# Pooled channel attention followed by a four-expert gated feed-forward layer

A Trainium2 kernel in raw Bass, and a series of changes to it. Each change is traced through the code, then its result is given.

The kernel programs each engine's queue by hand and orders the engines with counting semaphores. A layer norm, a pooled attention block and a second layer norm, which runs on into the feed-forward part, come first; `ln_vector` on the vector engine and `normalise` on the scalar engine write normalised tiles into `xnT`, which the tensor engine transposes and `take` copies out of PSUM. The feed-forward part then walks six chunks of 384 tokens in six pairs of hidden tiles: `first_product` fills banks 0-3, `gelu` reads them, and `second_product` runs two pairs later into banks 4 and 5, one expert at a time. Gates are spread through banks 6 and 7, `output` multiplies them into `yg`, and the sums are accumulated into `xs` and stored chunk by chunk. The first two chunks are unrolled with extra work between their pairs, and the other four run in a `Fori` loop.

## The inputs

The reference program's inputs, by name, type and shape:

~~~text
x: float32 [1, 96, 48, 48]
L0_conv_w_qkv: float32 [288, 96]
L0_conv_b_qkv: float32 [288]
L0_conv_w_dw: float32 [288, 1, 3, 3]
L0_conv_b_dw: float32 [288]
L0_conv_w_proj: float32 [96, 96]
L0_conv_b_proj: float32 [96]
L0_conv_temperature: float32 [8, 1, 1]
L0_conv_a1: float32 [1]
L0_conv_a2: float32 [1]
L0_conv_a3: float32 [1]
L0_conv_a4: float32 [1]
L0_ffn_gate_w: float32 [96, 4]
L0_ffn_gate_b: float32 [4]
L0_ffn_w1: float32 [4, 96, 384]
L0_ffn_b1: float32 [4, 384]
L0_ffn_w2: float32 [4, 384, 96]
L0_ffn_b2: float32 [4, 96]
~~~

## The kernel

This version passes the check below. Parts that the changes do not touch are left out, as marked.

~~~python
import concourse.bass as bass
from concourse import mybir
from contextlib import ExitStack
F32 = mybir.dt.float32
F32R = mybir.dt.float32r
BF16 = mybir.dt.bfloat16
I32 = mybir.dt.int32
ALU = mybir.AluOpType
ACT = mybir.ActivationFunctionType
AX = mybir.AxisListType
C = 96
IMG = 48
TOK = IMG * IMG
POOL = IMG // 2
PIX = POOL * POOL
PAD = POOL + 2
HEADS = 8
DH = C // HEADS
KEEP = (DH // 2, DH * 2 // 3, DH * 3 // 4, DH * 4 // 5)
E = 4
HID = 4 * C
HT = HID // 128
NH = E * HT
CH = 384
NCH = TOK // CH
TPC = CH // 128
NT = TOK // 128
HALF = NCH // 2
NPAIR = NH // 2
LAG = 2
IDLE = (29, 6, 0, 0, 14, 0, 4, 0)
TURNS_IN_FIRST = ((1, 2), (3,), (4, 5), (), (), ())
IDLE_CHUNKS = ((0, 0, 0, 0, 0, 0), (0, 0, 0, 0, 0, 0))
IDLE_SCORES = (0,1,0,1,0,0)
IDLE_TURN = ((0,3,3,0,0,0),(0,2,2,2,0,0))
SECOND_CHUNK = {3: ((0, 0), (0, 1)), 4: ((0, 2), (0, 3)), 5: ((1, 0), (1, 1))}
HIGH_BY_SCALAR = ((1,), (0, 2), (0, 2, 4))
KEPT = 6
TURN_GATES_AT = 2
LN_GROUPS = ((0, 3, 6), (0, 1, 3, 6))
BY_SCALAR = (1, 4)
QKV_BANKS = (0, 1, 2, 3, 6, 7)
TURN_AT = 4
HB = 3
BANK = 512
TB = PIX // C
HP = PIX // 2
P_QKV = 0
P_PROJ = P_QKV + 3 * C
P_GATE = P_PROJ + C
P_DW = P_GATE + E
P_SPLIT = P_DW + 27
P_BDW = P_SPLIT
P_BPROJ = P_BDW + 3
P_TEMP = P_BPROJ + 1
P_A = P_TEMP + 1
P_B2 = P_A + 4
P_END = P_B2 + E
K_ID = 0
K_BLK = K_ID + 128
K_TRI = K_BLK + C
K_TRIE = K_TRI + DH * DH
K_END = K_TRIE + E * E
QKV_ORDER = [(g, c) for half in range(2) for g in (2, 1, 0) for c in range(half * HALF, (half + 1) * HALF)]
def finished(q):
    return tuple(e for e in range(E) if (HT * e + HT - 1) // 2 == q)
def gated_now(c, p):
    if is_chunk(c, 0):
        return ()
    if is_chunk(c, 1):
        return SECOND_CHUNK.get(p, ())
    if p < LAG:
        return tuple((c - 1, e) for e in finished(p - LAG + NPAIR))
    return tuple((c, e) for e in finished(p - LAG))
def is_kept(c, e):
    return isinstance(c, int) and c * E + e < KEPT
def high_by_scalar(c, p):
    if is_chunk(c, 0):
        return p in HIGH_BY_SCALAR[0]
    return p in HIGH_BY_SCALAR[1 if is_chunk(c, 1) else 2]
def hi_count(c, p):
    each = [NPAIR - len(done) for done in HIGH_BY_SCALAR]
    now = p + 1 - sum(high_by_scalar(c, q) for q in range(p + 1))
    if is_chunk(c, 0):
        return now
    if is_chunk(c, 1):
        return each[0] + now
    return each[0] + each[1] + (c - 2) * each[2] + now
def is_chunk(c, n):
    return isinstance(c, int) and c == n
def build(nc, x, xt, par, b1, w1, w2, const, sel, out):
    ctx = ExitStack()
    with ctx:
        def sb(name, shape, dt=F32):
            return ctx.enter_context(nc.sbuf_tensor(name, shape, dt))
        def sem(name):
            return ctx.enter_context(nc.semaphore(name))
        psum = ctx.enter_context(nc.psum_tensor("psum", [128, 8 * BANK], F32))
        def bank(b, rows=C, cols=BANK, at=0):
            return psum[0:rows, b * BANK + at:b * BANK + at + cols]
# ... lines 101 to 172 left out
        gparts = sb("gparts", [128, NT * 3 * E], BF16)
        gateT = sb("gateT", [128, TOK], BF16)
        gb = sb("gb", [C, E * CH])
        hf = sb("hf", [128, 2 * 2 * CH])
        h_hi = sb("h_hi", [128, HB * 2 * CH], F32R)
        h_lo = sb("h_lo", [128, HB * 2 * CH], F32R)
        y0 = sb("y0", [C, KEPT * CH])
        yg = sb("yg", [C, E * CH])
        x_in = sem("x_in")
        xt_in = [sem(f"xt_in{i}") for i in range(2)]
        sel_in = sem("sel_in")
        par_in, cst_in, w1_in, w2_in = sem("par_in"), sem("cst_in"), sem("w1_in"), sem("w2_in")
        ones_set = sem("ones_set")
# ... lines 186 to 193 left out
        dve_chain = sem("dve_chain")
        ln = [{n: sem(f"ln{i}_{n}") for n in
               ("stats", "rstd", "by_vector", "by_scalar", "turned", "hi", "lo")} for i in range(2)]
        x2T_done = sem("x2T_done")
# ... lines 198 to 220 left out
        def padded(g):
            return pooled[:, g * PAD * PAD:(g + 1) * PAD * PAD].rearrange("p (a b) -> p a b", b=PAD)
        def tap(g, t, r0=0, rows=POOL):
            dy, dx = divmod(t, 3)
            return padded(g)[:, r0 + dy:r0 + dy + rows, dx:dx + POOL]
        def by_tile(t):
            return t[:, :].rearrange("p (t e) -> p t e", e=E)
        def per_expert(t):
            return t[:, :].unsqueeze(2).broadcast_to([128, NT, E])
        def grid(ap):
            return ap.rearrange("p (a b) -> p a b", b=POOL)
        def turn_bank(i, c):
            if i == 0:
                return 4 + c % 2
            return 2 + c if c else 0
        def v_buffer(t):
            ap, at = (vprod, t - 7) if t >= 7 else (xnT, t - 4) if t >= 4 else (xT, t - 1)
            return ap[0:C, at * PIX:(at + 1) * PIX]
        def tap_of(t, ap, b):
            dy, dx = divmod(t, 3)
            r = b * POOL // 2 + dy
            return ap[:, :].rearrange("p (a b) -> p a b", b=PAD)[:, r:r + POOL // 2, dx:dx + POOL]
        def x2_views(b, y):
            xv = xs[:, b * TOK // 2:(b + 1) * TOK // 2].rearrange("p (a y b x) -> p y a b x", y=2, b=POOL, x=2)
            return xv[:, y], grid(pr[:, b * HP:(b + 1) * HP]).unsqueeze(3).broadcast_to([C, POOL // 2, POOL, 2])
        def cols(ap, c, n=CH):
            return ap[:, bass.ds(c * n, n)]
        @block.sync
        def _(sp):
            hw = NT // 2 * C
            sp.dma_start(xT[:, 0:hw], xt[:, 0:hw]).then_inc(xt_in[0], 16)
            sp.dma_start(pars[:, :], par).then_inc(par_in, 16)
            sp.dma_start(w1s[0:C, :].rearrange("p (e h) -> p e h", e=E),
                         w1.rearrange("e d h -> d e h")).then_inc(w1_in, 16)
            sp.dma_start(w1s[C:C + 1, :], b1).then_inc(w1_in, 16)
            sp.dma_start(w2s[:, :].rearrange("p (j d) -> p j d", d=C),
                         w2.rearrange("e (t p) d -> p (e t) d", p=128)).then_inc(w2_in, 16)
            with sp.Fori(0, NCH) as c:
                sp.wait_ge(acc_done, c * E + E)
                sp.dma_start(out[:, bass.ds(c * CH, CH)], cols(xs, c)).then_inc(out_done, 16)
            sp.wait_ge(out_done, 16 * NCH)
        @block.gpsimd
        def _(pool):
            def low(dst, src, hi, done):
                return pool.tensor_tensor(dst, src, hi.bitcast(F32), ALU.subtract).then_inc(done, 1)
            def split_gates():
                pool.wait_ge(ginv_done, 1)
                pool.tensor_tensor(by_tile(gate), by_tile(gate), per_expert(ginv), ALU.mult).then_inc(gchain, 1)
                part = gparts[:, :].rearrange("p (t k e) -> p t k e", k=3, e=E)
                pool.wait_ge(gchain, 1)
                pool.tensor_copy(part[:, :, 0], by_tile(gate)).then_inc(gchain, 1)
                pool.wait_ge(gchain, 2)
                pool.tensor_tensor(by_tile(gs), by_tile(gate), part[:, :, 0], ALU.subtract).then_inc(gchain, 1)
                pool.wait_ge(gchain, 3)
                pool.tensor_copy(part[:, :, 1], by_tile(gs)).then_inc(gchain, 1)
                pool.wait_ge(gchain, 4)
                pool.tensor_tensor(part[:, :, 2], by_tile(gs), part[:, :, 1], ALU.subtract).then_inc(gparts_done, 1)
# ... lines 278 to 287 left out
            def low_diagonal(t):
                w = P_DW + 9 + t
                pool.tensor_scalar(diag_lo[:, t * C:(t + 1) * C], ident[0:C, 0:C],
                                   par_lo[0:C, w:w + 1].bitcast(F32), None, ALU.mult).then_inc(diag_set, 1)
            for t in range(5):
                low_diagonal(t)
            for c in range(NCH):
                pool.wait_ge(ln[0]["hi"], c + 1)
                low(cols(xn_lo, c)[0:C], cols(xn, c), cols(xn_hi, c)[0:C], ln[0]["lo"])
            for t in range(5, 9):
# ... lines 298 to 300 left out
            for t in range(1, 9):
                pool.wait_ge(vprod_done, t + 1)
                if t >= 2:
                    pool.wait_ge(v_ready, t - 1)
                pool.tensor_tensor(vc[:, :], vc[:, :], v_buffer(t), ALU.add).then_inc(v_ready, 1)
            pool.wait_ge(w_split, 2)
            low(w1_lo[:, :], w1s[:, :], w1_hi[:, :], w_split)
            pool.wait_ge(w_split, 3)
            low(w2_lo[:, :], w2s[:, :], w2_hi[:, :], w_split)
            pool.wait_ge(w_split, 4)
            pool.wait_ge(gate_split, 1)
            low(gate_r[:, E:2 * E], pars[:, P_GATE:P_GATE + E], gate_r[:, 0:E], gate_split)
            pool.wait_ge(gate_split, 2)
            pool.wait_ge(x_in, 16)
            pool.wait_ge(proj_ready, 2)
            for y in range(2):
                xv, pv = x2_views(1, y)
                pool.tensor_tensor(xv, xv, pv, ALU.add).then_inc(x2_ready[1], 1)
            pool.wait_ge(x2_ready[1], 2)
            pool.memset(gateT[:, :].bitcast(F32), 0.0).then_inc(ones_set, 1)
# ... lines 321 to 325 left out
            pool.wait_ge(sel_set, 2)
            for c in range(NCH):
                pool.wait_ge(ln[1]["hi"], c + 1)
                low(cols(xn_lo, c)[0:C], cols(xn, c), cols(xn_hi, c)[0:C], ln[1]["lo"])
            pool.wait_ge(ln[1]["lo"], NCH)
            split_gates()
            for c in range(NCH):
                for e in range(E if c < NCH - 1 else E - 1):
                    pool.wait_ge(y_gated, c * E + e + 1)
                    if e:
                        pool.wait_ge(acc_done, c * E + e)
                    pool.tensor_tensor(cols(xs, c), cols(xs, c), cols(yg, e), ALU.add).then_inc(acc_done, 1)
        @block.scalar
        def _(act):
# ... lines 340 to 342 left out
            act.dma_start(sels[:, :], sel).then_inc(sel_in, 16)
            act.dma_start(xs[:, :], x).then_inc(x_in, 16)
            act.wait_ge(cst_in, 16)
            act.activation(ident_b[:, :], ident, ACT.Copy).then_inc(ident_set, 1)
            act.wait_ge(par_in, 16)
            act.activation(par_hi[:, :], pars[:, 0:P_SPLIT], ACT.Copy).then_inc(par_split, 1)
            act.activation(gate_r[:, 0:E], pars[:, P_GATE:P_GATE + E], ACT.Copy).then_inc(gate_split, 1)
            for t in range(9):
                w = P_DW + 9 + t
                act.activation(diag_hi[:, t * C:(t + 1) * C], ident[0:C, 0:C], ACT.Copy,
                               scale=pars[0:C, w:w + 1]).then_inc(diag_set, 1)
            def normalise(i, c, src):
                act.wait_ge(ln[i]["rstd"], sum(c >= d for d in LN_GROUPS[i]))
                for k in range(c * TPC, (c + 1) * TPC):
                    act.activation(xnT[:, k * C:(k + 1) * C], src(k), ACT.Identity, scale=seed[:, k:k + 1],
                                   bias=nmr[:, k:k + 1]).then_inc(ln[i]["by_scalar"], 1)
            def take(i, c):
                act.wait_ge(ln[i]["turned"], c + 1)
                act.activation(cols(xn_hi, c)[0:C], bank(turn_bank(i, c), cols=CH), ACT.Copy)
                act.activation(cols(xn, c), bank(turn_bank(i, c), cols=CH), ACT.Copy).then_inc(ln[i]["hi"], 1)
            for half in range(2):
                normalise(0, BY_SCALAR[half], lambda k: xT[:, k * C:(k + 1) * C])
# ... lines 365 to 370 left out
            def v_product(t):
                w = pars[0:C, P_DW + 18 + t:P_DW + 19 + t]
                if t == 0:
                    act.activation(grid(vc[:, :]), tap(2, t), ACT.Identity, scale=w,
                                   bias=pars[0:C, P_BDW + 2:P_BDW + 3]).then_inc(vprod_done, 1)
                else:
                    act.activation(grid(v_buffer(t)), tap(2, t), ACT.Copy, scale=w).then_inc(vprod_done, 1)
# ... lines 378 to 384 left out
            for b in range(2):
                act.wait_ge(kconv_done, b + 1)
                act.activation(qkc[:, PIX + b * HP:PIX + (b + 1) * HP], bank(2 + b, cols=HP), ACT.Identity,
                               bias=pars[0:C, P_BDW + 1:P_BDW + 2]).then_inc(k_ready, 1)
            act.wait_ge(k_ready, 2)
            act.activation(sqj[:, :], qkc[:, PIX:], ACT.Square, accum_out=ssq[:, 1:2]).then_inc(ssq_done, 1)
# ... lines 391 to 395 left out
            act.wait_ge(nmax_done, 1)
            act.activation(ex[:, :], sc[:, :], ACT.Exp, bias=nmax[:, 0:1]).then_inc(exp_done, 1)
            for b in range(2):
                act.wait_ge(av_done, b + 1)
                act.activation(go[:, b * HP:(b + 1) * HP], bank(6 + b, cols=HP), ACT.Gelu).then_inc(gelu_o, 1)
            for b in range(2):
                act.wait_ge(proj_done, b + 1)
                act.activation(pr[:, b * HP:(b + 1) * HP], bank(b, cols=HP), ACT.Identity,
                               bias=pars[0:C, P_BPROJ:P_BPROJ + 1]).then_inc(proj_ready, 1)
            x2_tile = lambda k: bank(2 + k // TPC, 128, C, at=k % TPC * C)
            take(1, 0)
            normalise(1, BY_SCALAR[0], x2_tile)
            def gelu(c, p):
                act.wait_ge(l1_done, c * NPAIR + p + 1)
                if not (is_chunk(c, 0) and p < 2):
                    act.wait_ge(h_split, c * NPAIR + p - 1)
                src = psum[:, (p % 2) * 2 * BANK:(p % 2 + 1) * 2 * BANK].rearrange(
                    "p (j n) -> p j n", n=BANK)[:, :, 0:CH]
                if high_by_scalar(c, p):
                    if not (is_chunk(c, 0) and p < HB):
                        act.wait_ge(l2_done, 2 * (c * NPAIR + p - HB + 1))
                    act.activation(cols(h_hi, p % HB, 2 * CH).rearrange("p (j n) -> p j n", n=CH), src, ACT.Gelu)
                act.activation(cols(hf, p % 2, 2 * CH).rearrange("p (j n) -> p j n", n=CH), src,
                               ACT.Gelu).then_inc(gelu_done, 1)
            def gates(c, e):
                act.wait_ge(gb_done, c * E + e + 1)
                if not is_chunk(c, 0):
                    act.wait_ge(y_gated, (c - 1) * E + e + 1)
                act.activation(cols(gb, e), bank(6 + e % 2, cols=CH), ACT.Copy).then_inc(gb_copied, 1)
            def take_gates(b):
                act.wait_ge(gT_done, b + 1)
                act.activation(gateT[0:3 * E, b * 768:(b + 1) * 768],
                               psum[0:3 * E, (6 + b % 2) * BANK:(6 + b % 2) * BANK + 384].bitcast(BF16),
                               ACT.Copy).then_inc(gT_copied, 1)
            def keep_outputs(c, q):
                for e in finished(q):
                    if c * E + e < KEPT:
                        act.wait_ge(l2_done, c * NH + (e + 1) * HT)
                        act.activation(cols(y0, c * E + e), bank(4 + e % 2, cols=CH), ACT.Identity,
                                       bias=pars[0:C, P_B2 + e:P_B2 + e + 1]).then_inc(y0_done, 1)
            def chunk(c):
                for p in range(NPAIR):
                    gelu(c, p)
                    if is_chunk(c, 0):
                        if p == 1:
                            normalise(1, BY_SCALAR[1], x2_tile)
                        for d in TURNS_IN_FIRST[p]:
                            take(1, d)
                        if p == 4:
                            act.wait_ge(gscore_done, NCH)
                            act.activation(g8[:, :], bank(7, 128, NT * 2 * E), ACT.Copy).then_inc(gscore_copied, 1)
                        if p >= LAG:
                            keep_outputs(c, p - LAG)
                        if p == 4:
                            act.wait_ge(gsub_done, 1)
                            act.activation(ge[:, :], gs[:, :], ACT.Exp).then_inc(gexp_done, 1)
                    if is_chunk(c, 1):
                        if p < LAG:
                            keep_outputs(0, p - LAG + NPAIR)
                        else:
                            keep_outputs(1, p - LAG)
                        if p == TURN_GATES_AT:
                            act.wait_ge(ones_set, 2)
                            take_gates(0)
                            take_gates(1)
                        if p == TURN_GATES_AT + 1:
                            take_gates(2)
                    for d, e in gated_now(c, p):
                        gates(d, e)
            chunk(0)
            chunk(1)
            with act.Fori(2, NCH) as c:
                chunk(c)
            for q in range(NPAIR - LAG, NPAIR):
                for e in finished(q):
                    gates(NCH - 1, e)
        @block.vector
        def _(dve):
            chain = [0]
            def link(ins, meanwhile=None):
                chain[0] += 1
                ins.then_inc(dve_chain, 1)
                if meanwhile:
                    meanwhile()
                dve.wait_ge(dve_chain, chain[0])
            def rsqrt(y, v, nh, t, u, meanwhile=None):
                dve.tensor_scalar(nh, v, -0.5, None, ALU.mult)
                link(dve.tensor_scalar(y.bitcast(I32), v.bitcast(I32), -0.5, 1597463007.0, ALU.mult, ALU.add),
                     meanwhile)
                link(dve.tensor_tensor(t, y, y, ALU.mult), meanwhile)
                link(dve.tensor_tensor(t, t, nh, ALU.mult), meanwhile)
                dve.scalar_tensor_tensor(y, t, 1.5, y, ALU.add, ALU.mult)
                link(dve.scalar_tensor_tensor(u, t, 1.5, t, ALU.add, ALU.mult), meanwhile)
                link(dve.scalar_tensor_tensor(t, t, 1.5, u, ALU.add, ALU.mult), meanwhile)
                link(dve.scalar_tensor_tensor(y, t, 1.5, y, ALU.add, ALU.mult), meanwhile)
                link(dve.tensor_tensor(t, y, y, ALU.mult), meanwhile)
                link(dve.tensor_tensor(t, t, nh, ALU.mult), meanwhile)
                return dve.scalar_tensor_tensor(y, t, 1.5, y, ALU.add, ALU.mult)
            def ln_vector(i, eps, src, ready):
                done = ln[i]["stats"]
                urgent = i
                moments = mv[:, :].rearrange("p (t k) -> p t k", k=2)
                groups = [range(c * TPC, d * TPC) for c, d in zip(LN_GROUPS[i], LN_GROUPS[i][1:])]
                def statistics(k):
                    ready(k)
                    dve.bn_stats(stats[:, k * 6:(k + 1) * 6], src(k)).then_inc(done, 1)
                def normalise(k):
                    dve.tensor_scalar(xnT[:, k * C:(k + 1) * C], src(k), mv[:, 2 * k:2 * k + 1],
                                      seed[:, k:k + 1], ALU.subtract, ALU.mult).then_inc(ln[i]["by_vector"], 1)
                def by_vector(tiles):
                    return [(normalise, k) for k in tiles if k // TPC not in BY_SCALAR]
                for k in groups[0]:
                    statistics(k)
                for n, tiles in enumerate(groups):
                    z = slice(tiles[0], tiles[-1] + 1)
                    for k in tiles:
                        dve.wait_ge(done, k + 1)
                        ins = dve.bn_aggr(mv[:, 2 * k:2 * k + 2], stats[:, k * 6:(k + 1) * 6])
                    others = iter((by_vector(groups[n - 1]) if n > urgent else []) +
                                  ([(statistics, k) for k in groups[n + 1]] if n + 1 < len(groups) else []))
                    def meanwhile():
                        for work, k in others:
                            work(k)
                            break
                    link(ins, meanwhile)
                    link(dve.tensor_scalar(var[:, z], moments[:, z, 1], eps, None, ALU.add))
                    link(rsqrt(seed[:, z], var[:, z], nhalf[:, z], newton[:, z], newton2[:, z], meanwhile))
                    dve.scalar_tensor_tensor(nmr[:, z], moments[:, z, 0], -1.0, seed[:, z], ALU.mult,
                                             ALU.mult).then_inc(ln[i]["rstd"], 1)
                    for work, k in (by_vector(tiles) if n < urgent else []):
                        work(k)
                    for work, k in others:
                        work(k)
                for work, k in by_vector(groups[-1]):
                    work(k)
            def x_arrives(k):
                if k % (NT // 2) == 0:
                    dve.wait_ge(xt_in[k // (NT // 2)], 16)
# ... lines 534 to 536 left out
            for n, (g, c) in enumerate(QKV_ORDER):
                dve.wait_ge(qkv_done, n + 1)
                src = bank(QKV_BANKS[n % 6], cols=CH).rearrange("p (a y b x) -> p a b y x", y=2, b=POOL, x=2)
                dve.tensor_reduce(padded(g)[:, 1 + 4 * c:5 + 4 * c, 1:1 + POOL], src, AX.XY,
                                  ALU.max).then_inc(pool_done, 1)
            dve.wait_ge(pool_done, 18)
            for t in range(9):
                w = pars[0:C, P_DW + t:P_DW + t + 1]
                for b in range(2):
# ... lines 546 to 549 left out
                    else:
                        dve.wait_ge(qtap_done, 2 * (t - 1) + b + 1)
                        ins = dve.scalar_tensor_tensor(o, i, w, o, ALU.mult, ALU.add)
                    ins.then_inc(qtap_done if t < 8 else qconv_done, 1)
            dve.wait_ge(qconv_done, 2)
            dve.wait_ge(ssq_done, 1)
# ... lines 556 to 595 left out
            for y in range(2):
                xv, pv = x2_views(0, y)
                dve.tensor_tensor(xv, xv, pv, ALU.add).then_inc(x2_ready[0], 1)
            def x2_arrives(k):
                if k % TPC == 0:
                    dve.wait_ge(x2T_done, k // TPC + 1)
            ln_vector(1, 1e-5, lambda k: bank(2 + k // TPC, 128, C, at=k % TPC * C), x2_arrives)
            def scores_less_maximum():
                dve.wait_ge(gscore_copied, 1)
                g8v = g8[:, :].rearrange("p (t k e) -> p t k e", k=2, e=E)
                link(dve.tensor_tensor(by_tile(gs), g8v[:, :, 0], g8v[:, :, 1], ALU.add))
                link(dve.tensor_reduce(gm[:, :], by_tile(gs), AX.X, ALU.max))
                dve.tensor_tensor(by_tile(gs), by_tile(gs), per_expert(gm), ALU.subtract).then_inc(gsub_done, 1)
            def compare_experts():
                dve.wait_ge(gexp_done, 1)
                link(dve.tensor_reduce(gm[:, :], by_tile(ge), AX.X, ALU.add))
                link(dve.reciprocal(gm[:, :], gm[:, :]))
                link(dve.tensor_tensor(by_tile(gs), by_tile(ge), per_expert(gm), ALU.mult))
                g4 = gcmp[:, :].rearrange("p (t i j) -> p t i j", i=E, j=E)
                other = by_tile(gs).unsqueeze(2).broadcast_to([128, NT, E, E])
                own = by_tile(gs).unsqueeze(3).broadcast_to([128, NT, E, E])
                link(dve.tensor_tensor(g4, other, own, ALU.is_gt))
                for i in range(1, E):
                    dve.tensor_tensor(g4[:, :, i, 0:i], other[:, :, i, 0:i], own[:, :, i, 0:i],
                                      ALU.is_ge).then_inc(gcompared, 1)
            def sum_chosen():
                dve.wait_ge(gcompared, E - 1)
                g4 = gcmp[:, :].rearrange("p (t i j) -> p t i j", i=E, j=E)
                link(dve.tensor_reduce(grank[:, :], g4, AX.X, ALU.add))
                link(dve.scalar_tensor_tensor(gate[:, :], grank[:, :], 2.0, gs[:, :], ALU.is_lt, ALU.mult))
                link(dve.tensor_reduce(gm[:, :], by_tile(gate), AX.X, ALU.add))
                link(dve.tensor_scalar(gm[:, :], gm[:, :], 1e-9, None, ALU.add))
                dve.reciprocal(ginv[:, :], gm[:, :]).then_inc(ginv_done, 1)
            def output(c, e):
                dve.wait_ge(gb_copied, c * E + e + 1)
                if not is_chunk(c, 0):
                    dve.wait_ge(acc_done, (c - 1) * E + e + 1)
                if is_kept(c, e):
                    dve.wait_ge(y0_done, c * E + e + 1)
                    dve.tensor_tensor(cols(yg, e), cols(y0, c * E + e), cols(gb, e), ALU.mult).then_inc(y_gated, 1)
                else:
                    dve.wait_ge(l2_done, c * NH + (e + 1) * HT)
                    dve.scalar_tensor_tensor(cols(yg, e), bank(4 + e % 2, cols=CH),
                                             pars[0:C, P_B2 + e:P_B2 + e + 1], cols(gb, e),
                                             ALU.add, ALU.mult).then_inc(y_gated, 1)
            def chunk(c):
                for p in range(NPAIR):
                    n = c * NPAIR + p
                    if is_chunk(c, 0) and p == 4:
                        scores_less_maximum()
                    if is_chunk(c, 0) and p == 5:
                        compare_experts()
                    dve.wait_ge(gelu_done, n + 1)
                    if not (is_chunk(c, 0) and p < HB):
                        dve.wait_ge(l2_done, 2 * (n - HB + 1))
                    h = cols(hf, p % 2, 2 * CH)
                    hi, lo = cols(h_hi, p % HB, 2 * CH), cols(h_lo, p % HB, 2 * CH)
                    if not high_by_scalar(c, p):
                        dve.tensor_copy(hi, h).then_inc(hi_copied, 1)
                        dve.wait_ge(hi_copied, hi_count(c, p))
                    dve.tensor_tensor(lo, h, hi.bitcast(F32), ALU.subtract).then_inc(h_split, 1)
                    if is_chunk(c, 0) and p == 5:
                        sum_chosen()
                    for d, e in gated_now(c, p):
                        output(d, e)
            chunk(0)
            chunk(1)
            with dve.Fori(2, NCH) as c:
                chunk(c)
            for q in range(NPAIR - LAG, NPAIR):
                for e in finished(q):
                    output(NCH - 1, e)
            dve.wait_ge(y_gated, NCH * E)
            dve.wait_ge(acc_done, NCH * E - 1)
            dve.tensor_tensor(cols(xs, NCH - 1), cols(xs, NCH - 1), cols(yg, E - 1), ALU.add).then_inc(acc_done, 1)
        @block.tensor
        def _(pe):
            def idle(n, b):
                for _ in range(n):
                    pe.matmul(bank(b, 128), idle_b[:, 0:128], idle_b[:, :], start=True, stop=True)
            def turn_back(i, c):
                if i == 0 and c >= 2:
                    pe.wait_ge(ln[i]["hi"], c - 1)
                which = "by_scalar" if c in BY_SCALAR else "by_vector"
                before = sum((d in BY_SCALAR) == (c in BY_SCALAR) for d in range(c)) * TPC
                if i == 1 and c:
                    pe.wait_ge(ln[i][which], before + TPC)
                idle(IDLE_TURN[i][c], turn_bank(i, c))
                for t in range(TPC):
                    k = c * TPC + t
                    pe.wait_ge(ln[i][which], before + t + 1)
                    ins = pe.transpose(bank(turn_bank(i, c), cols=128, at=t * 128), xnT[:, k * C:(k + 1) * C], ident)
                ins.then_inc(ln[i]["turned"], 1)
            def three(o, w_hi, w_lo, m_hi, m_lo, start=True, stop=True):
                pe.matmul(o, w_hi, m_hi, start=start, stop=False)
                pe.matmul(o, w_lo, m_hi, start=False, stop=False)
                return pe.matmul(o, w_hi, m_lo, start=False, stop=stop)
# ... lines 693 to 695 left out
            for n, (g, c) in enumerate(QKV_ORDER):
# ... lines 697 to 704 left out
                if g == 2:
                    pe.wait_ge(ln[0]["lo"], c + 1)
                if n >= 6:
                    pe.wait_ge(pool_done, n - 5)
# ... lines 709 to 725 left out
            def turn(g, b):
                for t in range(TB // 2):
                    at = g * PIX + b * HP + t * C
                    ins = pe.transpose(bank(4 + 2 * g + b, cols=C, at=t * C), qkc[:, at:at + C], ident[0:C, 0:C])
                ins.then_inc(qkT_done, 1)
# ... lines 731 to 761 left out
            for c in range(NCH):
                pe.wait_ge(x2_ready[c // HALF], 2)
                for t in range(TPC):
                    k = c * TPC + t
                    ins = pe.transpose(bank(2 + c, 128, C, at=t * C), xs[:, k * 128:(k + 1) * 128], ident[0:C, 0:C])
                ins.then_inc(x2T_done, 1)
            idle(IDLE[6], 0)
            turn_back(1, 0)
            def gate_scores(d):
                pe.wait_ge(ln[1]["lo"], d + 1)
                for k in range(d * TPC, (d + 1) * TPC):
                    w = slice(k * 128, (k + 1) * 128)
                    pe.matmul(bank(7, 128, 2 * E, at=k * 2 * E), xn_hi[:, w], gate_r[:, :], start=True, stop=False,
                              skip_group_check=True)
                    ins = pe.matmul(bank(7, 128, E, at=k * 2 * E), xn_lo[:, w], gate_r[:, 0:E], start=False,
                                    stop=True, skip_group_check=True)
                ins.then_inc(gscore_done, 1)
                idle(IDLE_SCORES[d], 6)
            def turn_gates(b):
                if b == 0:
                    pe.wait_ge(gparts_done, 1)
                    pe.wait_ge(sel_set, 2)
                if b == 2:
                    pe.wait_ge(gT_copied, 1)
                dst = psum[0:3 * E, (6 + b % 2) * BANK:(6 + b % 2) * BANK + 384].bitcast(BF16)
                for t in range(6):
                    k = b * 6 + t
                    ins = pe.transpose(dst[:, t * 128:(t + 1) * 128],
                                       gparts[:, k * 3 * E:(k + 1) * 3 * E], ident_b[:, :])
                ins.then_inc(gT_done, 1)
            idle(IDLE[1], 1)
            pe.wait_ge(ln[1]["hi"], 1)
            pe.wait_ge(ln[1]["lo"], 1)
            pe.wait_ge(w_split, 4)
            def first_product(c, p):
                for j in (2 * p, 2 * p + 1):
                    w = slice(j * 128, (j + 1) * 128)
                    ins = three(bank(2 * (p % 2) + j % 2, 128, CH), w1_hi[:, w], w1_lo[:, w], cols(xn_hi, c),
                                cols(xn_lo, c))
                ins.then_inc(l1_done, 1)
            def spread(c, e):
                if not (is_chunk(c, 0) and e < 2):
                    pe.wait_ge(gb_copied, c * E + e - 1)
                elif e == 0:
                    pe.wait_ge(gT_copied, 3)
                pe.matmul(bank(6 + e % 2, cols=CH), sel_b[:, e * C:(e + 1) * C], cols(gateT, c),
                          start=True, stop=True).then_inc(gb_done, 1)
            def output_bank_free(c, e):
                if is_chunk(c, 0) and e < 2:
                    return
                if is_kept(c, e - 2):
                    pe.wait_ge(y0_done, c * E + e - 1)
                else:
                    pe.wait_ge(y_gated, c * E + e - 1)
            def second_product(c, q):
                pe.wait_ge(h_split, c * NPAIR + q + 1)
                for j in (2 * q, 2 * q + 1):
                    e, t = divmod(j, HT)
                    if t == 0:
                        output_bank_free(c, e)
                    o = bank(4 + e % 2, cols=CH)
                    w = slice(j * C, (j + 1) * C)
                    at = (q % HB) * 2 * CH + (j % 2) * CH
                    ins = three(o, w2_hi[:, w], w2_lo[:, w], h_hi[:, at:at + CH], h_lo[:, at:at + CH],
                                start=(t == 0), stop=(t == HT - 1))
                    ins.then_inc(l2_done, 1)
            def chunk(c):
                for p in range(NPAIR):
                    if not (is_chunk(c, 0) and p < 2):
                        pe.wait_ge(gelu_done, c * NPAIR + p - 1)
                    if is_chunk(c, 0) and p == 1:
                        pe.wait_ge(ln[1]["hi"], 2)
                    if is_chunk(c, 0) or is_chunk(c, 1):
                        idle(IDLE_CHUNKS[c][p], 2 * (p % 2))
                    first_product(c, p)
                    if is_chunk(c, 0):
                        if p < LAG:
                            for d in TURNS_IN_FIRST[p]:
                                turn_back(1, d)
                        if p == LAG:
                            pe.wait_ge(ln[1]["hi"], 3)
                        if p == LAG + 1:
                            pe.wait_ge(ln[1]["hi"], NCH)
                            pe.wait_ge(gate_split, 2)
                            gate_scores(0)
                            gate_scores(1)
                        if p == LAG + 2:
                            gate_scores(4)
                            gate_scores(5)
                    if is_chunk(c, 1) and p == TURN_GATES_AT + 1:
                        turn_gates(2)
                    if p >= LAG:
                        second_product(c, p - LAG)
                    elif not is_chunk(c, 0):
                        second_product(c - 1, p - LAG + NPAIR)
                    if is_chunk(c, 0) and p == LAG:
                        for d in TURNS_IN_FIRST[p]:
                            turn_back(1, d)
                    if is_chunk(c, 0) and p == LAG + 1:
                        gate_scores(2)
                        gate_scores(3)
                    if is_chunk(c, 1) and p == TURN_GATES_AT:
                        turn_gates(0)
                        turn_gates(1)
                    for d, e in gated_now(c, p):
                        spread(d, e)
            chunk(0)
            chunk(1)
            with pe.Fori(2, NCH) as c:
                chunk(c)
            for q in range(NPAIR - LAG, NPAIR):
                for e in finished(q):
                    spread(NCH - 1, e)
                second_product(NCH - 1, q)
def _constants():
    import numpy as np
    k = np.zeros((128, K_END), np.float32)
    k[:, K_ID:K_ID + 128] = np.eye(128)
    k[:C, K_BLK:K_BLK + C] = np.kron(np.eye(HEADS), np.ones((DH, DH)))
    k[:, K_TRI:K_TRI + DH * DH] = np.tril(np.ones((DH, DH)), -1).reshape(-1)
    k[:, K_TRIE:K_TRIE + E * E] = np.tril(np.ones((E, E)), -1).reshape(-1)
    return k
def kernel(x, L0_conv_w_qkv, L0_conv_b_qkv, L0_conv_w_dw, L0_conv_b_dw, L0_conv_w_proj, L0_conv_b_proj,
# ... lines 885 to 904 left out
    arrays = {
# ... lines 906 to 912 left out
        "sel": np.tile(np.repeat(np.eye(E, dtype=np.float32), C, axis=1), (3, 1)),
    }
    nc = bacc.Bacc("TRN2", target_bir_lowering=False, num_devices=1)
    args = [nc.dram_tensor(n, a.shape, mb.dt.float32, kind="ExternalInput").ap() for n, a in arrays.items()]
    out = nc.dram_tensor("out", (C, TOK), mb.dt.float32, kind="ExternalOutput").ap()
# ... lines 918 to 921 left out
~~~

## The check

Each version is built for the chip and then run in the instruction-level simulator with its race detector on. The run must end, and the outputs must be finite and agree with the reference within bounds. A version can fail by a data race (a PSUM bank conflict among them), a semaphore race, a deadlock, NaN or inf, wrong values, a read of memory that it has not written, or a refusal by the build. The simulator fills memory that was never written with NaN and refuses most reads of bytes that still belong to an earlier tile.

## Change 1, to the kernel above

~~~diff
--- before.py
+++ after.py
@@ -31,11 +31,10 @@
 IDLE = (29, 6, 0, 0, 14, 0, 4, 0)
 TURNS_IN_FIRST = ((1, 2), (3,), (4, 5), (), (), ())
 IDLE_CHUNKS = ((0, 0, 0, 0, 0, 0), (0, 0, 0, 0, 0, 0))
-IDLE_SCORES = (0,1,0,1,0,0)
+IDLE_SCORES = (1,1,1,1,1,0)
 IDLE_TURN = ((0,3,3,0,0,0),(0,2,2,2,0,0))
-SECOND_CHUNK = {3: ((0, 0), (0, 1)), 4: ((0, 2), (0, 3)), 5: ((1, 0), (1, 1))}
-HIGH_BY_SCALAR = ((1,), (0, 2), (0, 2, 4))
-KEPT = 6
+SECOND_CHUNK = {3: ((0, 0), (0, 1), (0, 2)), 4: ((0, 3), (1, 0), (1, 1))}
+HIGH_BY_SCALAR = ((1,), (0, 2), (1, 3, 5))
 TURN_GATES_AT = 2
 LN_GROUPS = ((0, 3, 6), (0, 1, 3, 6))
 BY_SCALAR = (1, 4)
@@ -72,8 +71,6 @@
     if p < LAG:
         return tuple((c - 1, e) for e in finished(p - LAG + NPAIR))
     return tuple((c, e) for e in finished(p - LAG))
-def is_kept(c, e):
-    return isinstance(c, int) and c * E + e < KEPT
 def high_by_scalar(c, p):
     if is_chunk(c, 0):
         return p in HIGH_BY_SCALAR[0]
@@ -176,7 +173,7 @@
         hf = sb("hf", [128, 2 * 2 * CH])
         h_hi = sb("h_hi", [128, HB * 2 * CH], F32R)
         h_lo = sb("h_lo", [128, HB * 2 * CH], F32R)
-        y0 = sb("y0", [C, KEPT * CH])
+        y0 = sb("y0", [C, E * CH])
         yg = sb("yg", [C, E * CH])
         x_in = sem("x_in")
         xt_in = [sem(f"xt_in{i}") for i in range(2)]
@@ -330,7 +327,7 @@
             pool.wait_ge(ln[1]["lo"], NCH)
             split_gates()
             for c in range(NCH):
-                for e in range(E if c < NCH - 1 else E - 1):
+                for e in range(E):
                     pool.wait_ge(y_gated, c * E + e + 1)
                     if e:
                         pool.wait_ge(acc_done, c * E + e)
@@ -427,12 +424,11 @@
                 act.activation(gateT[0:3 * E, b * 768:(b + 1) * 768],
                                psum[0:3 * E, (6 + b % 2) * BANK:(6 + b % 2) * BANK + 384].bitcast(BF16),
                                ACT.Copy).then_inc(gT_copied, 1)
-            def keep_outputs(c, q):
+            def keep_outputs(q):
                 for e in finished(q):
-                    if c * E + e < KEPT:
-                        act.wait_ge(l2_done, c * NH + (e + 1) * HT)
-                        act.activation(cols(y0, c * E + e), bank(4 + e % 2, cols=CH), ACT.Identity,
-                                       bias=pars[0:C, P_B2 + e:P_B2 + e + 1]).then_inc(y0_done, 1)
+                    act.wait_ge(l2_done, (e + 1) * HT)
+                    act.activation(cols(y0, e), bank(4 + e % 2, cols=CH), ACT.Identity,
+                                   bias=pars[0:C, P_B2 + e:P_B2 + e + 1]).then_inc(y0_done, 1)
             def chunk(c):
                 for p in range(NPAIR):
                     gelu(c, p)
@@ -445,15 +441,13 @@
                             act.wait_ge(gscore_done, NCH)
                             act.activation(g8[:, :], bank(7, 128, NT * 2 * E), ACT.Copy).then_inc(gscore_copied, 1)
                         if p >= LAG:
-                            keep_outputs(c, p - LAG)
+                            keep_outputs(p - LAG)
                         if p == 4:
                             act.wait_ge(gsub_done, 1)
                             act.activation(ge[:, :], gs[:, :], ACT.Exp).then_inc(gexp_done, 1)
                     if is_chunk(c, 1):
                         if p < LAG:
-                            keep_outputs(0, p - LAG + NPAIR)
-                        else:
-                            keep_outputs(1, p - LAG)
+                            keep_outputs(p - LAG + NPAIR)
                         if p == TURN_GATES_AT:
                             act.wait_ge(ones_set, 2)
                             take_gates(0)
@@ -511,7 +505,7 @@
                     for k in tiles:
                         dve.wait_ge(done, k + 1)
                         ins = dve.bn_aggr(mv[:, 2 * k:2 * k + 2], stats[:, k * 6:(k + 1) * 6])
-                    others = iter((by_vector(groups[n - 1]) if n > urgent else []) +
+                    others = iter((by_vector(groups[n - 1]) if n else []) +
                                   ([(statistics, k) for k in groups[n + 1]] if n + 1 < len(groups) else []))
                     def meanwhile():
                         for work, k in others:
@@ -630,9 +624,9 @@
                 dve.wait_ge(gb_copied, c * E + e + 1)
                 if not is_chunk(c, 0):
                     dve.wait_ge(acc_done, (c - 1) * E + e + 1)
-                if is_kept(c, e):
-                    dve.wait_ge(y0_done, c * E + e + 1)
-                    dve.tensor_tensor(cols(yg, e), cols(y0, c * E + e), cols(gb, e), ALU.mult).then_inc(y_gated, 1)
+                if is_chunk(c, 0):
+                    dve.wait_ge(y0_done, e + 1)
+                    dve.tensor_tensor(cols(yg, e), cols(y0, e), cols(gb, e), ALU.mult).then_inc(y_gated, 1)
                 else:
                     dve.wait_ge(l2_done, c * NH + (e + 1) * HT)
                     dve.scalar_tensor_tensor(cols(yg, e), bank(4 + e % 2, cols=CH),
@@ -665,9 +659,6 @@
             for q in range(NPAIR - LAG, NPAIR):
                 for e in finished(q):
                     output(NCH - 1, e)
-            dve.wait_ge(y_gated, NCH * E)
-            dve.wait_ge(acc_done, NCH * E - 1)
-            dve.tensor_tensor(cols(xs, NCH - 1), cols(xs, NCH - 1), cols(yg, E - 1), ALU.add).then_inc(acc_done, 1)
         @block.tensor
         def _(pe):
             def idle(n, b):
@@ -807,10 +798,11 @@
                 pe.matmul(bank(6 + e % 2, cols=CH), sel_b[:, e * C:(e + 1) * C], cols(gateT, c),
                           start=True, stop=True).then_inc(gb_done, 1)
             def output_bank_free(c, e):
-                if is_chunk(c, 0) and e < 2:
-                    return
-                if is_kept(c, e - 2):
-                    pe.wait_ge(y0_done, c * E + e - 1)
+                if is_chunk(c, 0):
+                    if e >= 2:
+                        pe.wait_ge(y0_done, e - 1)
+                elif is_chunk(c, 1) and e < 2:
+                    pe.wait_ge(y0_done, E + e - 1)
                 else:
                     pe.wait_ge(y_gated, c * E + e - 1)
             def second_product(c, q):
@@ -870,9 +862,9 @@
             with pe.Fori(2, NCH) as c:
                 chunk(c)
             for q in range(NPAIR - LAG, NPAIR):
+                second_product(NCH - 1, q)
                 for e in finished(q):
                     spread(NCH - 1, e)
-                second_product(NCH - 1, q)
 def _constants():
     import numpy as np
     k = np.zeros((128, K_END), np.float32)
~~~

The change keeps only the first chunk's outputs in `y0`, moves gate work and the last accumulation, and lets `ln_vector` queue the previous group's `by_vector` work whenever `n` is nonzero. Two things are to be checked: whether `output_bank_free` waits for the reader of each bank's previous output, and whether each tile is normalised once, so that `ln[1]["by_vector"]` counts what `turn_back` assumes.

Bank `4 + e % 2` last held the output two experts back. In the first chunk e=2 and e=3 wait for `y0_done` 1 and 2, the copies of experts 0 and 1. In the second, `E + e - 1` gives 3 and 4, the copies of experts 2 and 3. Elsewhere `y_gated >= c * E + e - 1` counts through that output. Each reader is covered.

`ln_vector(1, ...)` has `urgent = 1` and groups of tiles 0-2, 3-8 and 9-17. At n=0, `by_vector(tiles) if n < urgent else []` normalises tiles 0-2; at n=1, `if n else []` lists them again. The six statistics of the second group fit into the nine `meanwhile` calls of n=0, so the `done` waits at n=1 concern earlier instructions only. The first `link` at n=1 then issues `normalise(0)` before its own wait.

Two writes of `xnT` columns 0-95 stand unordered; the Trainium skill, "VectorE: DVE Perf Modes", says the drain between operations is no data-visibility fence. The repeats also bring `by_vector` to 6 before chunk 2 is normalised, releasing `turn_back(1, 2)` early, but that takes three repeats and the double write comes with the first.

Verdict: it fails with a data race.

Result: the version failed with a data race.

~~~text
RaceCondition: Single-core race (core 0)
WRITE(xnT) without proper synchronization with prior op WRITE(xnT) which is DVE instruction #172, but this WRITE is only synchronized with DVE instructions through #170.
Prior Instruction I-825 : DVE TensorScalarPtr out=[dt.float32@xnT_set:[[1728, 128], [1, 96]]] in=[dt.float32@psum_set+1024:[[4096, 128], [1, 96]], dt.float32@mv_set:[[36, 128], [1, 1]], dt.float32@seed_set:[[18, 128], [1, 1]]] op0=AluOpType.subtract reverse0=False op1=AluOpType.mult reverse1=False apply_transpose=False is_tensor_scalar_addr=False is_scalar_tensor_tensor=False is_tensor_tensor_scan=False negate_second_output=False  update:S[ln1_by_vector]++1
[cut]
~~~

## Change 2, to the kernel above

~~~diff
--- before.py
+++ after.py
@@ -31,11 +31,10 @@
 IDLE = (29, 6, 0, 0, 14, 0, 4, 0)
 TURNS_IN_FIRST = ((1, 2), (3,), (4, 5), (), (), ())
 IDLE_CHUNKS = ((0, 0, 0, 0, 0, 0), (0, 0, 0, 0, 0, 0))
-IDLE_SCORES = (0,1,0,1,0,0)
+IDLE_SCORES = (1,1,1,1,1,0)
 IDLE_TURN = ((0,3,3,0,0,0),(0,2,2,2,0,0))
-SECOND_CHUNK = {3: ((0, 0), (0, 1)), 4: ((0, 2), (0, 3)), 5: ((1, 0), (1, 1))}
-HIGH_BY_SCALAR = ((1,), (0, 2), (0, 2, 4))
-KEPT = 6
+SECOND_CHUNK = {3: ((0, 0), (0, 1), (0, 2)), 4: ((0, 3), (1, 0), (1, 1))}
+HIGH_BY_SCALAR = ((1,), (0, 2), (1, 3, 5))
 TURN_GATES_AT = 2
 LN_GROUPS = ((0, 3, 6), (0, 1, 3, 6))
 BY_SCALAR = (1, 4)
@@ -72,8 +71,6 @@
     if p < LAG:
         return tuple((c - 1, e) for e in finished(p - LAG + NPAIR))
     return tuple((c, e) for e in finished(p - LAG))
-def is_kept(c, e):
-    return isinstance(c, int) and c * E + e < KEPT
 def high_by_scalar(c, p):
     if is_chunk(c, 0):
         return p in HIGH_BY_SCALAR[0]
@@ -176,7 +173,7 @@
         hf = sb("hf", [128, 2 * 2 * CH])
         h_hi = sb("h_hi", [128, HB * 2 * CH], F32R)
         h_lo = sb("h_lo", [128, HB * 2 * CH], F32R)
-        y0 = sb("y0", [C, KEPT * CH])
+        y0 = sb("y0", [C, E * CH])
         yg = sb("yg", [C, E * CH])
         x_in = sem("x_in")
         xt_in = [sem(f"xt_in{i}") for i in range(2)]
@@ -330,7 +327,7 @@
             pool.wait_ge(ln[1]["lo"], NCH)
             split_gates()
             for c in range(NCH):
-                for e in range(E if c < NCH - 1 else E - 1):
+                for e in range(E):
                     pool.wait_ge(y_gated, c * E + e + 1)
                     if e:
                         pool.wait_ge(acc_done, c * E + e)
@@ -427,12 +424,11 @@
                 act.activation(gateT[0:3 * E, b * 768:(b + 1) * 768],
                                psum[0:3 * E, (6 + b % 2) * BANK:(6 + b % 2) * BANK + 384].bitcast(BF16),
                                ACT.Copy).then_inc(gT_copied, 1)
-            def keep_outputs(c, q):
+            def keep_outputs(q):
                 for e in finished(q):
-                    if c * E + e < KEPT:
-                        act.wait_ge(l2_done, c * NH + (e + 1) * HT)
-                        act.activation(cols(y0, c * E + e), bank(4 + e % 2, cols=CH), ACT.Identity,
-                                       bias=pars[0:C, P_B2 + e:P_B2 + e + 1]).then_inc(y0_done, 1)
+                    act.wait_ge(l2_done, (e + 1) * HT)
+                    act.activation(cols(y0, e), bank(4 + e % 2, cols=CH), ACT.Identity,
+                                   bias=pars[0:C, P_B2 + e:P_B2 + e + 1]).then_inc(y0_done, 1)
             def chunk(c):
                 for p in range(NPAIR):
                     gelu(c, p)
@@ -445,15 +441,13 @@
                             act.wait_ge(gscore_done, NCH)
                             act.activation(g8[:, :], bank(7, 128, NT * 2 * E), ACT.Copy).then_inc(gscore_copied, 1)
                         if p >= LAG:
-                            keep_outputs(c, p - LAG)
+                            keep_outputs(p - LAG)
                         if p == 4:
                             act.wait_ge(gsub_done, 1)
                             act.activation(ge[:, :], gs[:, :], ACT.Exp).then_inc(gexp_done, 1)
                     if is_chunk(c, 1):
                         if p < LAG:
-                            keep_outputs(0, p - LAG + NPAIR)
-                        else:
-                            keep_outputs(1, p - LAG)
+                            keep_outputs(p - LAG + NPAIR)
                         if p == TURN_GATES_AT:
                             act.wait_ge(ones_set, 2)
                             take_gates(0)
@@ -630,9 +624,9 @@
                 dve.wait_ge(gb_copied, c * E + e + 1)
                 if not is_chunk(c, 0):
                     dve.wait_ge(acc_done, (c - 1) * E + e + 1)
-                if is_kept(c, e):
-                    dve.wait_ge(y0_done, c * E + e + 1)
-                    dve.tensor_tensor(cols(yg, e), cols(y0, c * E + e), cols(gb, e), ALU.mult).then_inc(y_gated, 1)
+                if is_chunk(c, 0):
+                    dve.wait_ge(y0_done, e + 1)
+                    dve.tensor_tensor(cols(yg, e), cols(y0, e), cols(gb, e), ALU.mult).then_inc(y_gated, 1)
                 else:
                     dve.wait_ge(l2_done, c * NH + (e + 1) * HT)
                     dve.scalar_tensor_tensor(cols(yg, e), bank(4 + e % 2, cols=CH),
@@ -665,9 +659,6 @@
             for q in range(NPAIR - LAG, NPAIR):
                 for e in finished(q):
                     output(NCH - 1, e)
-            dve.wait_ge(y_gated, NCH * E)
-            dve.wait_ge(acc_done, NCH * E - 1)
-            dve.tensor_tensor(cols(xs, NCH - 1), cols(xs, NCH - 1), cols(yg, E - 1), ALU.add).then_inc(acc_done, 1)
         @block.tensor
         def _(pe):
             def idle(n, b):
@@ -807,10 +798,11 @@
                 pe.matmul(bank(6 + e % 2, cols=CH), sel_b[:, e * C:(e + 1) * C], cols(gateT, c),
                           start=True, stop=True).then_inc(gb_done, 1)
             def output_bank_free(c, e):
-                if is_chunk(c, 0) and e < 2:
-                    return
-                if is_kept(c, e - 2):
-                    pe.wait_ge(y0_done, c * E + e - 1)
+                if is_chunk(c, 0):
+                    if e >= 2:
+                        pe.wait_ge(y0_done, e - 1)
+                elif is_chunk(c, 1) and e < 2:
+                    pe.wait_ge(y0_done, E + e - 1)
                 else:
                     pe.wait_ge(y_gated, c * E + e - 1)
             def second_product(c, q):
@@ -870,9 +862,9 @@
             with pe.Fori(2, NCH) as c:
                 chunk(c)
             for q in range(NPAIR - LAG, NPAIR):
+                second_product(NCH - 1, q)
                 for e in finished(q):
                     spread(NCH - 1, e)
-                second_product(NCH - 1, q)
 def _constants():
     import numpy as np
     k = np.zeros((128, K_END), np.float32)
~~~

The change keeps only the first chunk's outputs in `y0`, gates the second chunk's experts earlier, alters `HIGH_BY_SCALAR`, and gives the last accumulation back to the `gpsimd` block. Two things are to be checked: whether `output_bank_free` waits for the reader of each bank's previous output, and whether the new `SECOND_CHUNK` order of `spread`, `gates` and `output` can proceed without a circular wait.

Bank `4 + e % 2` is reused every second expert. In the first chunk experts 0 and 1 start at q=0 and q=1, behind the `ln[1]["hi"]` waits for 3 and `NCH`, so `take` has read both banks; experts 2 and 3 wait for `y0_done` 1 and 2. In the second, experts 0 and 1 wait for 3 and 4, the copies of experts 2 and 3. Later starts wait for `y_gated >= c * E + e - 1`, the output two back.

At p=3, `spread(0, 0)` needs `gT_copied` 3, which `take_gates` supplies before any `gates`; `spread(0, 2)` needs `gb_copied` 1, and `gates(0, 0)` needs only `gb_done` 1. At p=4 the spreads need `gb_copied` 2, 3 and 4. `gates(1, 0)` and `gates(1, 1)` need `y_gated` 1 and 2, from p=3. `output(1, 1)` needs `l2_done` 18, which `second_product(1, 2)` reaches before the spreads. At p=5 `second_product(1, 3)` needs `y_gated` 5, from p=4. Every wait points backwards. In the loop the scalar pairs 1, 3 and 5 still number three, so `hi_count` still advances by three per chunk, and `gelu` waits there for `l2_done` of the pair three back, which the tensor engine issues one pair earlier. The `gpsimd` loop over `range(E)` brings `acc_done` to 24, the last value `sync` awaits.

Verdict: it passes the check.

Result: the version passed the check.

## Change 3, on top of change 2

This one passes the check and is taken as given; some later changes start from it.

~~~diff
--- before.py
+++ after.py
@@ -28,11 +28,10 @@
 HALF = NCH // 2
 NPAIR = NH // 2
 LAG = 2
-IDLE = (29, 6, 0, 0, 14, 0, 4, 0)
+IDLE = (29, 4, 0, 0, 14, 0, 16, 0)
 TURNS_IN_FIRST = ((1, 2), (3,), (4, 5), (), (), ())
 IDLE_CHUNKS = ((0, 0, 0, 0, 0, 0), (0, 0, 0, 0, 0, 0))
-IDLE_SCORES = (1,1,1,1,1,0)
-IDLE_TURN = ((0,3,3,0,0,0),(0,2,2,2,0,0))
+IDLE_TURN = ((0, 3, 3, 0, 0, 0), (0, 2, 2, 0, 0, 0))
 SECOND_CHUNK = {3: ((0, 0), (0, 1), (0, 2)), 4: ((0, 3), (1, 0), (1, 1))}
 HIGH_BY_SCALAR = ((1,), (0, 2), (1, 3, 5))
 TURN_GATES_AT = 2
@@ -767,7 +766,6 @@
                     ins = pe.matmul(bank(7, 128, E, at=k * 2 * E), xn_lo[:, w], gate_r[:, 0:E], start=False,
                                     stop=True, skip_group_check=True)
                 ins.then_inc(gscore_done, 1)
-                idle(IDLE_SCORES[d], 6)
             def turn_gates(b):
                 if b == 0:
                     pe.wait_ge(gparts_done, 1)
~~~

## Change 4, on top of change 3

~~~diff
--- before.py
+++ after.py
@@ -486,7 +486,6 @@
                 return dve.scalar_tensor_tensor(y, t, 1.5, y, ALU.add, ALU.mult)
             def ln_vector(i, eps, src, ready):
                 done = ln[i]["stats"]
-                urgent = i
                 moments = mv[:, :].rearrange("p (t k) -> p t k", k=2)
                 groups = [range(c * TPC, d * TPC) for c, d in zip(LN_GROUPS[i], LN_GROUPS[i][1:])]
                 def statistics(k):
@@ -504,7 +503,7 @@
                     for k in tiles:
                         dve.wait_ge(done, k + 1)
                         ins = dve.bn_aggr(mv[:, 2 * k:2 * k + 2], stats[:, k * 6:(k + 1) * 6])
-                    others = iter((by_vector(groups[n - 1]) if n > urgent else []) +
+                    others = iter((by_vector(groups[n - 1]) if n else []) +
                                   ([(statistics, k) for k in groups[n + 1]] if n + 1 < len(groups) else []))
                     def meanwhile():
                         for work, k in others:
@@ -515,8 +514,6 @@
                     link(rsqrt(seed[:, z], var[:, z], nhalf[:, z], newton[:, z], newton2[:, z], meanwhile))
                     dve.scalar_tensor_tensor(nmr[:, z], moments[:, z, 0], -1.0, seed[:, z], ALU.mult,
                                              ALU.mult).then_inc(ln[i]["rstd"], 1)
-                    for work, k in (by_vector(tiles) if n < urgent else []):
-                        work(k)
                     for work, k in others:
                         work(k)
                 for work, k in by_vector(groups[-1]):
@@ -778,7 +775,6 @@
                     ins = pe.transpose(dst[:, t * 128:(t + 1) * 128],
                                        gparts[:, k * 3 * E:(k + 1) * 3 * E], ident_b[:, :])
                 ins.then_inc(gT_done, 1)
-            idle(IDLE[1], 1)
             pe.wait_ge(ln[1]["hi"], 1)
             pe.wait_ge(ln[1]["lo"], 1)
             pe.wait_ge(w_split, 4)
@@ -817,17 +813,16 @@
                     ins.then_inc(l2_done, 1)
             def chunk(c):
                 for p in range(NPAIR):
+                    if is_chunk(c, 0) or is_chunk(c, 1):
+                        idle(IDLE_CHUNKS[c][p], 6)
                     if not (is_chunk(c, 0) and p < 2):
                         pe.wait_ge(gelu_done, c * NPAIR + p - 1)
                     if is_chunk(c, 0) and p == 1:
                         pe.wait_ge(ln[1]["hi"], 2)
-                    if is_chunk(c, 0) or is_chunk(c, 1):
-                        idle(IDLE_CHUNKS[c][p], 2 * (p % 2))
                     first_product(c, p)
                     if is_chunk(c, 0):
-                        if p < LAG:
-                            for d in TURNS_IN_FIRST[p]:
-                                turn_back(1, d)
+                        for d in TURNS_IN_FIRST[p]:
+                            turn_back(1, d)
                         if p == LAG:
                             pe.wait_ge(ln[1]["hi"], 3)
                         if p == LAG + 1:
~~~

The change removes the `urgent` ordering from `ln_vector`, drops the `IDLE[1]` matmuls, moves the chunk idles to bank 6, and runs `TURNS_IN_FIRST` right after `first_product` for every pair. Two things are to be checked: whether each tile is still normalised once, after its `seed` is ready, and whether `turn_back(1, d)` runs once for each chunk, so that `take` reads settled banks.

With `if n else []`, `ln_vector(1, ...)` normalises tiles 0-2 during n=1, the vector part of tiles 3-8 during n=2, and that of tiles 9-17 in the final loop: 3 + 3 + 6 = 12 increments of `by_vector`, each tile once. The `link` around `rsqrt` waits for a group's `seed` before the next n begins, so that place holds.

`TURNS_IN_FIRST[2]` is `(4, 5)`. The loop after `first_product` now runs it at p=2, but the block `if is_chunk(c, 0) and p == LAG:` after `second_product` is untouched and runs it again. The first pass brings `turned` to 5 and 6, and 5 is what `take(1, 4)` awaits. The tensor engine then needs only `hi` 3, from chunks 0-2, and `h_split` 1 to reach the second `turn_back(1, 4)`; its wait for `by_scalar` 6 is already met.

So the second pass writes bank 6 while `take(1, 4)` may be reading it, with no semaphore between them. The Trainium skill, "PSUM — Partial Sum Buffer", calls such an overlap a collision that can corrupt the read. `turn_back(1, 5)` repeats the fault on bank 7, later in both queues.

Verdict: it fails with a data race.

Result: the version failed with a data race.

~~~text
PsumBankConflict: PSUM bank conflict (core 0): Activation READ(psum) and the earlier PE WRITE(psum) both use PSUM bank 6, partitions 0-31, and nothing orders them: the earlier instruction is PE instruction #282 and engine Activation is only synchronized with PE instructions through #270. Two engines may not access one 2048-byte PSUM bank within the same 32-partition quadrant at the same time, reads included and whether or not their bytes overlap (here partitions 0-95 on PE and 0-95 on Activation): the bank is one single-ported RAM per partition and the hardware does not arbitrate. On trn2 the NEFF runs to completion and NRT reports TRAINIUM_NC_ERROR_TYPE_PSUM_COLLISION (NRT_EXEC_COMPLETED_WITH_ERR, code 1004), a colliding read can return corrupted data and a colliding Activation or DVE write is mostly dropped; measured for every pairing of a PE write, an Activation read or write and a DVE read or write in one block, clean across quadrants and across banks. Order the two with a semaphore wait, or put them on different banks. (neuron-cc's scheduler fences such pairs, in a pass concourse does not run; Tile serializes the accesses to each PSUM bank.)
[cut]
~~~

## Change 5, on top of change 2

~~~diff
--- before.py
+++ after.py
@@ -780,7 +780,6 @@
                     ins = pe.transpose(dst[:, t * 128:(t + 1) * 128],
                                        gparts[:, k * 3 * E:(k + 1) * 3 * E], ident_b[:, :])
                 ins.then_inc(gT_done, 1)
-            idle(IDLE[1], 1)
             pe.wait_ge(ln[1]["hi"], 1)
             pe.wait_ge(ln[1]["lo"], 1)
             pe.wait_ge(w_split, 4)
~~~

The change removes the `IDLE[1]` idle matmuls on bank 1 that preceded the tensor engine's waits for the first product. Two things are to be checked: whether everything that later reads bank 1 is written by another instruction first, and whether the remaining waits alone keep `first_product` from overwriting banks 0 and 1 before the scalar engine has read them.

After the projection, bank 1 is read only by `gelu` at even p, whose `src` spans banks 0 and 1, columns `0:CH`. `first_product` at even p writes bank 0 for j = 2p and bank 1 for j = 2p + 1, all 128 rows and 384 columns, and `three` begins with `start=True`. `gelu` waits for `l1_done` at `c * NPAIR + p + 1`, raised by the last of those matmuls. The `idle` call carried no `then_inc`, so no count shrinks, and no reader saw its data.

Before the first `first_product`, the projection's reads of banks 0 and 1 raise `proj_ready` to 2; `gpsimd` waits for that before raising `x2_ready[1]`, and the tensor engine has waited for `x2_ready[1]` at 2. Bank 0 then holds the transposes for `take(1, 0)`, and `pe.wait_ge(ln[1]["hi"], 1)` covers that read. From p=2 on, `gelu_done >= c * NPAIR + p - 1` counts through the pair two back, the last user of the same banks. None of these waits depended on the removed matmuls.

Verdict: it passes the check.

Result: the version passed the check.

## Change 6, on top of change 3

~~~diff
--- before.py
+++ after.py
@@ -28,9 +28,9 @@
 HALF = NCH // 2
 NPAIR = NH // 2
 LAG = 2
-IDLE = (29, 4, 0, 0, 14, 0, 16, 0)
+IDLE = (29, 6, 0, 0, 14, 0, 6, 0)
 TURNS_IN_FIRST = ((1, 2), (3,), (4, 5), (), (), ())
-IDLE_CHUNKS = ((0, 0, 0, 0, 0, 0), (0, 0, 0, 0, 0, 0))
+IDLE_CHUNKS = ((0, 3, 3, 1, 1, 1), (0, 0, 0, 0, 0, 0))
 IDLE_TURN = ((0, 3, 3, 0, 0, 0), (0, 2, 2, 0, 0, 0))
 SECOND_CHUNK = {3: ((0, 0), (0, 1), (0, 2)), 4: ((0, 3), (1, 0), (1, 1))}
 HIGH_BY_SCALAR = ((1,), (0, 2), (1, 3, 5))
@@ -817,6 +817,8 @@
                     ins.then_inc(l2_done, 1)
             def chunk(c):
                 for p in range(NPAIR):
+                    if is_chunk(c, 0) or is_chunk(c, 1):
+                        idle(IDLE_CHUNKS[c][p], 6)
                     if not (is_chunk(c, 0) and p < 2):
                         pe.wait_ge(gelu_done, c * NPAIR + p - 1)
                     if is_chunk(c, 0) and p == 1:
@@ -825,16 +827,13 @@
                         idle(IDLE_CHUNKS[c][p], 2 * (p % 2))
                     first_product(c, p)
                     if is_chunk(c, 0):
-                        if p < LAG:
-                            for d in TURNS_IN_FIRST[p]:
-                                turn_back(1, d)
+                        for d in TURNS_IN_FIRST[p]:
+                            turn_back(1, d)
                         if p == LAG:
                             pe.wait_ge(ln[1]["hi"], 3)
                         if p == LAG + 1:
-                            pe.wait_ge(ln[1]["hi"], NCH)
-                            pe.wait_ge(gate_split, 2)
-                            gate_scores(0)
-                            gate_scores(1)
+                            pe.wait_ge(ln[1]["hi"], 4)
+                            gate_scores(2)
                         if p == LAG + 2:
                             gate_scores(4)
                             gate_scores(5)
@@ -845,10 +844,11 @@
                     elif not is_chunk(c, 0):
                         second_product(c - 1, p - LAG + NPAIR)
                     if is_chunk(c, 0) and p == LAG:
-                        for d in TURNS_IN_FIRST[p]:
-                            turn_back(1, d)
+                        pe.wait_ge(ln[1]["hi"], NCH)
+                        pe.wait_ge(gate_split, 2)
+                        gate_scores(0)
+                        gate_scores(1)
                     if is_chunk(c, 0) and p == LAG + 1:
-                        gate_scores(2)
                         gate_scores(3)
                     if is_chunk(c, 1) and p == TURN_GATES_AT:
                         turn_gates(0)
~~~

The change adds idle matmuls on bank 6 and on the product banks during the first chunk, and moves `turn_back` and `gate_scores` earlier. Two things are to be checked: whether bank 7 has been read by `take` before the first `gate_scores` writes it, and whether the fifth chunk's `x2_tile` data in bank 6 have been read before `idle` writes there.

`take(1, 5)` reads bank 7 and raises `hi` to its sixth count. At p=2 the tensor engine now runs `pe.wait_ge(ln[1]["hi"], NCH)` before `gate_scores(0)`, and `NCH` is 6. Bank 7 is read before the scores are written.

Bank 6 holds `x2_tile` for tiles 12-14. Their last reader is `normalise(1, BY_SCALAR[1], x2_tile)`, which the scalar engine issues at p=1 after `gelu(0, 1)`, itself waiting for `l1_done` 2. At the top of p=2 the tensor engine runs three `idle` matmuls on bank 6. Before them it has waited for `hi` 2, `by_scalar` 3 and, in `turn_back(1, 3)`, `by_vector` 9; none counts those reads. `by_scalar` 6 is awaited only later, in `turn_back(1, 4)`. The write at p=2 and the scalar read of bank 6 are unordered.

The three `idle` matmuls at p=1 are a second fault. They precede `first_product(0, 1)`, and matmuls complete in program order (the Trainium skill, "TensorE: Matmul & The Clock Gate"), so they are ordered before the read and replace its data. That shows only in final values; the race is met at the read.

Verdict: it fails with a data race.

Result: the version failed with a data race.

~~~text
PsumBankConflict: PSUM bank conflict (core 0): Activation READ(psum) and the earlier PE WRITE(psum) both use PSUM bank 6, partitions 0-31, and nothing orders them: the earlier instruction is PE instruction #266 and engine Activation is only synchronized with PE instructions through #260. Two engines may not access one 2048-byte PSUM bank within the same 32-partition quadrant at the same time, reads included and whether or not their bytes overlap (here partitions 0-127 on PE and 0-127 on Activation): the bank is one single-ported RAM per partition and the hardware does not arbitrate. On trn2 the NEFF runs to completion and NRT reports TRAINIUM_NC_ERROR_TYPE_PSUM_COLLISION (NRT_EXEC_COMPLETED_WITH_ERR, code 1004), a colliding read can return corrupted data and a colliding Activation or DVE write is mostly dropped; measured for every pairing of a PE write, an Activation read or write and a DVE read or write in one block, clean across quadrants and across banks. Order the two with a semaphore wait, or put them on different banks. (neuron-cc's scheduler fences such pairs, in a pass concourse does not run; Tile serializes the accesses to each PSUM bank.)
[cut]
~~~
